# A change to a kernel

A Trainium2 kernel in Tile. Each change is traced through the code before it is run; then its result is given, and at the end why.

## The kernel

This version passes the check below.

~~~python
from contextlib import ExitStack
import concourse.bass as bass
import concourse.tile as tile
from concourse import mybir
from concourse.masks import make_identity
from concourse._compat import with_exitstack
F32 = mybir.dt.float32
U32 = mybir.dt.uint32
AF = mybir.ActivationFunctionType
ALU = mybir.AluOpType
AX = mybir.AxisListType
PSUM = bass.MemoryType.PSUM
DRAM = bass.MemoryType.DRAM
P = 128
EPS = 1e-5
BLK = 16
def _layernorm(nc, small, src, dst, mhalf):
    st = small.tile([P, 6], F32, tag="st", name="st")
    nc.vector.bn_stats(st, src)
    mv = small.tile([P, 2], F32, tag="mv", name="mv")
    nc.vector.bn_aggr(mv, st)
    ve = small.tile([P, 1], F32, tag="ve", name="ve")
    nc.vector.tensor_scalar(ve, mv[:, 1:2], EPS, None, ALU.add)
    rstd = small.tile([P, 1], F32, tag="rstd", name="rstd")
    nc.gpsimd.tensor_tensor(rstd, ve, mhalf, ALU.pow)
    nc.vector.tensor_scalar(dst, src, mv[:, 0:1], rstd, ALU.subtract, ALU.mult)
def _clamp_gate(nc, pool, out, src, mul):
    sgn = pool.tile([P, src.shape[-1]], F32, tag="sgn", name="sgn")
    nc.vector.tensor_scalar(sgn, src, 0.0, 2.0 * mul, ALU.is_ge, ALU.mult)
    mag = pool.tile([P, src.shape[-1]], F32, tag="mag", name="mag")
    nc.scalar.activation(mag, src, AF.Abs)
    nc.vector.tensor_scalar(mag, mag, 0.25, None, ALU.max)
    nc.vector.scalar_tensor_tensor(out, sgn, mul, mag, ALU.subtract, ALU.mult)
def _fp4(nc, work, small, src, dst, n, slope0):
    nb = n // BLK
    blocks = lambda t: t.rearrange("p (b k) -> p b k", k=BLK)
    spread = lambda t: t.unsqueeze(2).to_broadcast([P, nb, BLK])
    magic = float(2**21 + 1)
    am = small.tile([P, nb], F32, tag="am", name="am")
    nc.vector.tensor_reduce(am, blocks(src), AX.X, ALU.max, apply_absolute_value=True)
    sc = small.tile([P, nb], F32, tag="sc", name="sc")
    nc.vector.tensor_scalar(sc, am, 1.0 / 6.0, 1e-12, ALU.mult, ALU.max)
    rs = small.tile([P, nb], F32, tag="rs", name="rs")
    nc.vector.reciprocal(rs, sc)
    xn = work.tile([P, n], F32, tag="xn", name="xn")
    nc.vector.tensor_tensor(blocks(xn), blocks(src), spread(rs), ALU.mult)
    a = work.tile([P, n], F32, tag="a", name="a")
    nc.scalar.activation(a, xn, AF.Abs)
    e = work.tile([P, n], F32, tag="e", name="e")
    nc.scalar.activation(e, a, AF.Identity, bias=slope0, scale=2.2)
    nc.vector.scalar_tensor_tensor(e, a, 2.0, e, ALU.add, ALU.max)
    nc.vector.tensor_scalar(e.bitcast(U32), e.bitcast(U32), 0xFFE00000, None, ALU.bitwise_and)
    nc.vector.scalar_tensor_tensor(xn, e, magic, xn, ALU.mult, ALU.add)
    nc.vector.scalar_tensor_tensor(xn, e, -magic, xn, ALU.mult, ALU.add)
    nc.gpsimd.tensor_tensor(blocks(dst), blocks(xn), spread(sc), ALU.mult)
@with_exitstack
def mamba_then_fp4_ffn(
    ctx: ExitStack,
    tc: tile.TileContext,
    x: bass.AP,
    w_inT: bass.AP,
    w_conv: bass.AP,
    w_xpT: bass.AP,
    w_dtT: bass.AP,
    b_dt: bass.AP,
    a_log: bass.AP,
    d_skip: bass.AP,
    w_outT: bass.AP,
    w_gate: bass.AP,
    w_up: bass.AP,
    w_down: bass.AP,
    c: bass.AP,
    wmod: bass.AP,
    out: bass.AP,
):
    nc = tc.nc
    L, DM = x.shape
    DI = w_outT.shape[0]
    FF = w_gate.shape[0]
    NS = a_log.shape[2]
    RK = w_dtT.shape[0]
    NK = DM // P
    ND = DI // P
    NF = FF // P
    T = 512
    NJ = T // P
    NC = L // T
    NH = 2
    DH = ND // NH
    GN = 2
    NG = NS // GN
    glob = ctx.enter_context(tc.tile_pool(name="glob", bufs=1))
    dram = ctx.enter_context(tc.tile_pool(name="dram", bufs=1, space=DRAM))
    small = ctx.enter_context(tc.tile_pool(name="small", bufs=4))
    ident = glob.tile([P, P], F32, tag="ident", name="ident")
    make_identity(nc, ident)
    mhalf = glob.tile([P, 1], F32, tag="mhalf", name="mhalf")
    nc.gpsimd.memset(mhalf, -0.5)
    slope0 = glob.tile([P, 1], F32, tag="slope0", name="slope0")
    nc.gpsimd.memset(slope0, -1.72)
    sc = glob.tile([P, NK], F32, tag="silu_c", name="silu_c")
    x1 = dram.tile([L, DM], F32, tag="x1", name="x1")
    def mod_rows(pool, psum, wm, scb, idx):
        ps = psum.tile([P, DM], F32, tag="mm", name="mm_mod")
        for k in range(NK):
            nc.tensor.matmul(
                ps, lhsT=scb[:, k, :], rhs=wm[:, k, idx * DM : (idx + 1) * DM],
                start=(k == 0), stop=(k == NK - 1),
            )
        return ps
    def load_mod(pool, half):
        wm = pool.tile([P, NK, 3 * DM], F32, tag="wm", name="wm")
        nc.sync.dma_start(
            wm, wmod[:, half * 3 * DM : (half + 1) * 3 * DM].rearrange("(k p) n -> p k n", p=P)
        )
        scb = pool.tile([P, NK, P], F32, tag="scb", name="scb")
        nc.vector.tensor_copy(scb, sc.unsqueeze(2).to_broadcast([P, NK, P]))
        return wm, scb
    with ExitStack() as ma:
        wp = ma.enter_context(tc.tile_pool(name="wa", bufs=1))
        w_in = wp.tile([P, NK, 2 * DI], F32, tag="w_in", name="w_in")
        w_xp = wp.tile([P, ND, RK + 2 * NS], F32, tag="w_xp", name="w_xp")
        w_dt = wp.tile([RK, DI], F32, tag="w_dt", name="w_dt")
        w_o = wp.tile([P, ND, DM], F32, tag="w_o", name="w_o")
        cw = wp.tile([P, ND, 4], F32, tag="cw", name="cw")
        bdt = wp.tile([P, ND], F32, tag="bdt", name="bdt")
        dsk = wp.tile([P, ND], F32, tag="dsk", name="dsk")
        na = wp.tile([P, ND, NS], F32, tag="na", name="na")
        diag_d = wp.tile([P, ND, P], F32, tag="diag_d", name="diag_d")
        state = wp.tile([P, ND, NS], F32, tag="state", name="state")
        tail = wp.tile([P, ND, 3], F32, tag="tail", name="tail")
        sa = wp.tile([P, NK], F32, tag="sa", name="sa")
        ca1 = wp.tile([P, NK], F32, tag="ca1", name="ca1")
        with tc.tile_pool(name="modp", bufs=1) as mp, tc.tile_pool(
            name="modps", bufs=2, space=PSUM
        ) as mps:
            cc = mp.tile([P, NK], F32, tag="cc", name="cc")
            nc.sync.dma_start(cc, c)
            th = mp.tile([P, NK], F32, tag="th", name="th")
            nc.scalar.activation(th, cc, AF.Tanh, scale=0.5)
            nc.vector.tensor_scalar(cc, cc, 0.5, None, ALU.mult)
            nc.vector.scalar_tensor_tensor(sc, th, 1.0, cc, ALU.add, ALU.mult)
            wm, scb = load_mod(mp, 0)
            nc.scalar.dma_start(w_in, w_inT.rearrange("(k p) n -> p k n", p=P))
            nc.scalar.dma_start(cw, w_conv)
            nc.scalar.dma_start(w_xp, w_xpT.rearrange("(k p) n -> p k n", p=P))
            nc.scalar.dma_start(w_dt, w_dtT)
            nc.scalar.dma_start(bdt, b_dt)
            nc.scalar.dma_start(dsk, d_skip)
            nc.scalar.dma_start(na, a_log)
            nc.scalar.dma_start(w_o, w_outT.rearrange("(k p) n -> p k n", p=P))
            for idx, dst in ((0, sa), (1, ca1)):
                pc = mps.tile([P, NK], F32, tag="pc", name="pc")
                for f in range(NK):
                    for k in range(NK):
                        o = idx * DM + f * P
                        nc.tensor.matmul(
                            pc[:, f : f + 1], lhsT=wm[:, k, o : o + P], rhs=sc[:, k : k + 1],
                            start=(k == 0), stop=(k == NK - 1),
                        )
                if idx == 0:
                    nc.vector.tensor_copy(dst, pc)
                else:
                    nc.vector.tensor_scalar(dst, pc, 1.0, None, ALU.add)
            ga = mp.tile([P, DM], F32, tag="ga", name="ga")
            _clamp_gate(nc, mp, ga, mod_rows(mp, mps, wm, scb, 2), 0.5)
            for d in range(ND):
                nc.gpsimd.tensor_tensor(w_o[:, d, :], w_o[:, d, :], ga, ALU.mult)
        nc.scalar.activation(na, na, AF.Exp)
        nc.vector.tensor_scalar(na, na, -1.0, None, ALU.mult)
        nc.vector.tensor_scalar(cw, cw, 0.5, None, ALU.mult)
        for d in range(ND):
            nc.vector.tensor_scalar(diag_d[:, d, :], ident, dsk[:, d : d + 1], None, ALU.mult)
        nc.gpsimd.memset(state, 0.0)
        nc.gpsimd.memset(tail, 0.0)
        xp = ma.enter_context(tc.tile_pool(name="xp", bufs=2 * NJ))
        s1 = ma.enter_context(tc.tile_pool(name="s1", bufs=1))
        s2 = ma.enter_context(tc.tile_pool(name="s2", bufs=2))
        xcp = ma.enter_context(tc.tile_pool(name="xcp", bufs=2 * ND))
        zp = ma.enter_context(tc.tile_pool(name="zp", bufs=DH))
        scr = ma.enter_context(tc.tile_pool(name="scr", bufs=2, space=DRAM))
        pmm = ma.enter_context(tc.tile_pool(name="pmm", bufs=2, space=PSUM))
        pda = ma.enter_context(tc.tile_pool(name="pda", bufs=2, space=PSUM))
        py = ma.enter_context(tc.tile_pool(name="py", bufs=DH, space=PSUM))
        chunks = {}
        def mm_tile(name):
            return pmm.tile([P, T], F32, tag="mm", name=name)
        def front(ci):
            st = chunks[ci] = {"x": [], "xc": []}
            for j in range(NJ):
                xt = xp.tile([P, DM], F32, tag="x", name=f"x_{ci}_{j}")
                nc.sync.dma_start(xt, x[ci * T + j * P : ci * T + (j + 1) * P, :])
                st["x"].append(xt)
            hT = s2.tile([P, NK, T], F32, tag="hT", name=f"hT_{ci}")
            st["hT"] = hT
            yield
            for j in range(NJ):
                xh = s2.tile([P, DM], F32, tag="xh", name=f"xh_{ci}_{j}")
                _layernorm(nc, small, st["x"][j], xh, mhalf)
                pt = mm_tile(f"pt_{ci}_{j}")
                for k in range(NK):
                    nc.tensor.transpose(pt[:, k * P : (k + 1) * P], xh[:, k * P : (k + 1) * P], ident)
                for k in range(NK):
                    nc.scalar.activation(
                        hT[:, k, j * P : (j + 1) * P], pt[:, k * P : (k + 1) * P],
                        AF.Identity, bias=sa[:, k : k + 1], scale=ca1[:, k : k + 1],
                    )
                yield
            for d in range(ND):
                pi = mm_tile(f"pi_{ci}_{d}")
                for k in range(NK):
                    nc.tensor.matmul(
                        pi, lhsT=w_in[:, k, d * P : (d + 1) * P], rhs=hT[:, k, :],
                        start=(k == 0), stop=(k == NK - 1),
                    )
                raw = s2.tile([P, T + 3], F32, tag="raw", name=f"raw_{ci}_{d}")
                nc.gpsimd.tensor_copy(raw[:, 0:3], tail[:, d, :])
                nc.scalar.activation(raw[:, 3 : T + 3], pi, AF.Copy)
                nc.gpsimd.tensor_copy(tail[:, d, :], raw[:, T : T + 3])
                v = s2.tile([P, T], F32, tag="v", name=f"v_{ci}_{d}")
                nc.vector.tensor_scalar(v, raw[:, 3 : T + 3], cw[:, d, 3:4], None, ALU.mult)
                for k in (2, 1, 0):
                    nc.vector.scalar_tensor_tensor(
                        v, raw[:, k : k + T], cw[:, d, k : k + 1], v, ALU.mult, ALU.add
                    )
                nc.scalar.activation(raw[:, 0:T], v, AF.Tanh)
                xc = xcp.tile([P, T], F32, tag="xc", name=f"xc_{ci}_{d}")
                nc.vector.scalar_tensor_tensor(xc, raw[:, 0:T], 1.0, v, ALU.add, ALU.mult)
                st["xc"].append(xc)
                yield
            pb = mm_tile(f"pb_{ci}")
            for d in range(ND):
                nc.tensor.matmul(
                    pb[: RK + 2 * NS, :], lhsT=w_xp[:, d, :], rhs=st["xc"][d],
                    start=(d == 0), stop=(d == ND - 1),
                )
            dbc = s1.tile([RK + 2 * NS, T], F32, tag="dbc", name=f"dbc_{ci}")
            nc.scalar.activation(dbc, pb[: RK + 2 * NS, :], AF.Copy)
            bc = scr.tile([2 * NS, T], F32, tag="bc", name=f"bc_{ci}")
            nc.sync.dma_start(bc, dbc[RK:, :])
            st["dbc"], st["bc"] = dbc, bc
            yield
        def prep(s):
            ci, h = divmod(s, NH)
            dbc = chunks[ci]["dbc"]
            delta = s2.tile([P, DH, T], F32, tag="delta", name=f"delta_{s}")
            pos = s1.tile([P, DH, T], F32, tag="pos", name=f"pos_{s}")
            for i in range(DH):
                d = h * DH + i
                pd = mm_tile(f"pd_{s}_{i}")
                nc.tensor.matmul(
                    pd, lhsT=w_dt[:, d * P : (d + 1) * P], rhs=dbc[:RK, :], start=True, stop=True
                )
                nc.scalar.activation(delta[:, i, :], pd, AF.Abs, bias=bdt[:, d : d + 1])
                nc.vector.tensor_scalar(
                    pos[:, i, :], pd, bdt[:, d : d + 1], 0.0, ALU.add, ALU.max
                )
            nc.scalar.activation(delta, delta, AF.Exp, scale=-1.0)
            for i in range(DH):
                e1 = s1.tile([P, T], F32, tag="e1", name=f"e1_{s}_{i}")
                nc.vector.tensor_scalar(e1, delta[:, i, :], 1.0, None, ALU.add)
                nc.vector.scalar_tensor_tensor(
                    e1, e1, 1.0, delta[:, i, :], ALU.subtract, ALU.subtract
                )
                nc.gpsimd.tensor_tensor(pos[:, i, :], pos[:, i, :], e1, ALU.subtract)
            nc.scalar.activation(delta, delta, AF.Ln, bias=1.0)
            for i in range(DH):
                nc.gpsimd.tensor_tensor(delta[:, i, :], delta[:, i, :], pos[:, i, :], ALU.add)
            return delta
        def start(s, i, delta):
            ci, h = divmod(s, NH)
            d = h * DH + i
            st = chunks[ci]
            xc = st["xc"][d]
            y = py.tile([P, T], F32, tag="y", name=f"y_{s}_{i}")
            nc.tensor.matmul(y, lhsT=diag_d[:, d, :], rhs=xc, start=True, stop=False)
            nc.vector.tensor_tensor(xc, delta[:, i, :], xc, ALU.mult)
            pz = mm_tile(f"pz_{s}_{i}")
            for k in range(NK):
                o = DI + d * P
                nc.tensor.matmul(
                    pz, lhsT=w_in[:, k, o : o + P], rhs=st["hT"][:, k, :],
                    start=(k == 0), stop=(k == NK - 1),
                )
            z = zp.tile([P, T], F32, tag="z", name=f"z_{s}_{i}")
            nc.scalar.activation(z, pz, AF.Tanh, scale=0.5)
            nc.vector.scalar_tensor_tensor(z, z, 1.0, pz, ALU.add, ALU.mult)
            return y, z
        def load_bc(s, g):
            ci = s // NH
            t = s2.tile([P, 2, GN, T], F32, tag="bcb", name=f"bcb_{s}_{g}")
            src = chunks[ci]["bc"].rearrange("(b n) t -> b n t", b=2)[:, g * GN : (g + 1) * GN, :]
            nc.sync.dma_start(t, src.partition_broadcast(P))
            return t
        def scan(s, g, i, bct, delta, y):
            ci, h = divmod(s, NH)
            d = h * DH + i
            du = chunks[ci]["xc"][d]
            db = s2.tile([P, GN, T], F32, tag="db", name=f"db_{s}_{g}_{i}")
            nc.gpsimd.tensor_tensor(
                db, bct[:, 0], du.unsqueeze(1).to_broadcast([P, GN, T]), ALU.mult
            )
            hs = s2.tile([P, GN, T], F32, tag="hs", name=f"hs_{s}_{g}_{i}")
            for q in range(GN):
                n = g * GN + q
                da = pda.tile([P, T], F32, tag="da", name=f"da_{s}_{n}_{i}")
                nc.scalar.activation(da, delta[:, i, :], AF.Exp, scale=na[:, d, n : n + 1])
                nc.vector.tensor_tensor_scan(
                    hs[:, q, :], da, db[:, q, :], state[:, d, n : n + 1], ALU.mult, ALU.add
                )
            nc.scalar.activation(
                state[:, d, g * GN : (g + 1) * GN], hs[:, :, T - 1], AF.Copy
            )
            nc.vector.tensor_tensor(hs, hs, bct[:, 1], ALU.mult)
            for q in range(GN):
                nc.tensor.matmul(
                    y, lhsT=ident, rhs=hs[:, q, :], start=False,
                    stop=(g == NG - 1 and q == GN - 1),
                )
        def finish(ci):
            st = chunks.pop(ci)
            for j in range(NJ):
                po = mm_tile(f"po_{ci}_{j}")
                for d in range(ND):
                    nc.tensor.matmul(
                        po, lhsT=st["xc"][d][:, j * P : (j + 1) * P], rhs=w_o[:, d, :],
                        start=(d == 0), stop=(d == ND - 1),
                    )
                xt = st["x"][j]
                nc.vector.tensor_tensor(xt, xt, po, ALU.add)
                nc.sync.dma_start(x1[ci * T + j * P : ci * T + (j + 1) * P, :], xt)
        NSTEP = NH * NC
        for _ in front(0):
            pass
        cur_delta = prep(0)
        cur = [start(0, i, cur_delta) for i in range(DH)]
        steps, total, done = None, NJ + ND + 2, 0
        PREP = NG // 2
        slots = NG * (NH - 1) + PREP
        for s in range(NSTEP):
            ci, h = divmod(s, NH)
            if h == 0 and ci + 1 < NC:
                steps, done = front(ci + 1), 0
            nxt_delta, nxt = None, []
            for g in range(NG):
                slot = h * NG + g
                if g == PREP and s + 1 < NSTEP:
                    nxt_delta = prep(s + 1)
                bct = load_bc(s, g)
                for i in range(DH):
                    scan(s, g, i, bct, cur_delta, cur[i][0])
                    if g == NG - 1:
                        d = h * DH + i
                        yt = chunks[ci]["xc"][d]
                        nc.vector.tensor_tensor(yt, cur[i][1], cur[i][0], ALU.mult)
                        if s + 1 < NSTEP:
                            nxt.append(start(s + 1, i, nxt_delta))
                if steps is not None:
                    want = min(total, -(-total * (slot + 1) // slots))
                    while done < want:
                        next(steps)
                        done += 1
            if h == NH - 1:
                finish(ci)
            cur, cur_delta = nxt, nxt_delta
    with ExitStack() as fa:
        wq = fa.enter_context(tc.tile_pool(name="wq", bufs=1))
        wg = wq.tile([P, NK, FF], F32, tag="wg", name="wg")
        wu = wq.tile([P, NK, FF], F32, tag="wu", name="wu")
        wd = wq.tile([P, NF, DM], F32, tag="wd", name="wd")
        sb = wq.tile([P, DM], F32, tag="sb", name="sb")
        cb1 = wq.tile([P, DM], F32, tag="cb1", name="cb1")
        work = fa.enter_context(tc.tile_pool(name="fwork", bufs=2))
        fsm = fa.enter_context(tc.tile_pool(name="fsm", bufs=3))
        io = fa.enter_context(tc.tile_pool(name="fio", bufs=3))
        ptp = fa.enter_context(tc.tile_pool(name="ptp", bufs=2, space=PSUM))
        pgu = fa.enter_context(tc.tile_pool(name="pgu", bufs=2, space=PSUM))
        pdn = fa.enter_context(tc.tile_pool(name="pdn", bufs=2, space=PSUM))
        def transposed(src, nblk, put):
            for b0 in range(0, nblk, 4):
                nb = min(4, nblk - b0)
                pt = ptp.tile([P, 4, P], F32, tag="mm", name="pt")
                for b in range(nb):
                    nc.tensor.transpose(pt[:, b, :], src[:, (b0 + b) * P : (b0 + b + 1) * P], ident)
                put(b0, nb, pt)
        with tc.tile_pool(name="fmod", bufs=1) as mp:
            wm, scb = load_mod(mp, 1)
            nc.vector.tensor_copy(sb, mod_rows(mp, ptp, wm, scb, 0))
            nc.vector.tensor_scalar(cb1, mod_rows(mp, ptp, wm, scb, 1), 1.0, None, ALU.add)
            gb = mp.tile([P, DM], F32, tag="gb", name="gb")
            _clamp_gate(nc, mp, gb, mod_rows(mp, ptp, wm, scb, 2), 1.0)
            for wsrc, wdst in ((w_gate, wg), (w_up, wu)):
                for r in range(NF):
                    raw = work.tile([P, FF], F32, tag="h", name="wraw")
                    nc.sync.dma_start(raw[:, :DM], wsrc[r * P : (r + 1) * P, :])
                    q = work.tile([P, DM], F32, tag="xq", name="wq_q")
                    _fp4(nc, work, fsm, raw[:, :DM], q, DM, slope0)
                    transposed(q, NK, lambda b0, nb, pt: nc.scalar.activation(
                        wdst[:, b0 : b0 + nb, r * P : (r + 1) * P], pt[:, :nb, :], AF.Copy))
            for r in range(NK):
                raw = work.tile([P, FF], F32, tag="h", name="wraw")
                nc.sync.dma_start(raw, w_down[r * P : (r + 1) * P, :])
                q = work.tile([P, FF], F32, tag="q", name="wq_q")
                _fp4(nc, work, fsm, raw, q, FF, slope0)
                transposed(q, NF, lambda b0, nb, pt: nc.vector.tensor_tensor(
                    wd[:, b0 : b0 + nb, r * P : (r + 1) * P], pt[:, :nb, :],
                    gb[:, r * P : (r + 1) * P].unsqueeze(1).to_broadcast([P, nb, P]), ALU.mult))
        NT = L // P
        NCH = [(o, min(512, FF - o)) for o in range(0, FF, 512)]
        def head(t):
            xt = io.tile([P, DM], F32, tag="x1", name=f"x1_{t}")
            nc.sync.dma_start(xt, x1[t * P : (t + 1) * P, :])
            h2 = work.tile([P, DM], F32, tag="h2", name=f"h2_{t}")
            _layernorm(nc, small, xt, h2, mhalf)
            nc.gpsimd.tensor_tensor(h2, h2, cb1, ALU.mult)
            nc.gpsimd.tensor_tensor(h2, h2, sb, ALU.add)
            q = work.tile([P, DM], F32, tag="xq", name=f"xq_{t}")
            _fp4(nc, work, fsm, h2, q, DM, slope0)
            return xt, q
        def up(t, q):
            qT = work.tile([P, NK, P], F32, tag="xqT", name=f"xqT_{t}")
            transposed(q, NK, lambda b0, nb, pt: nc.scalar.activation(
                qT[:, b0 : b0 + nb, :], pt[:, :nb, :], AF.Copy))
            hb = work.tile([P, FF], F32, tag="h", name=f"h_{t}")
            for o, w in NCH:
                pg = pgu.tile([P, 512], F32, tag="pg", name=f"pg_{t}_{o}")
                pu = pgu.tile([P, 512], F32, tag="pu", name=f"pu_{t}_{o}")
                for ps, wt in ((pg, wg), (pu, wu)):
                    for k in range(NK):
                        nc.tensor.matmul(
                            ps[:, :w], lhsT=qT[:, k, :], rhs=wt[:, k, o : o + w],
                            start=(k == 0), stop=(k == NK - 1),
                        )
                g = work.tile([P, 512], F32, tag="g", name=f"g_{t}_{o}")
                nc.scalar.activation(g[:, :w], pg[:, :w], AF.Silu)
                nc.vector.tensor_tensor(hb[:, o : o + w], g[:, :w], pu[:, :w], ALU.mult)
            hq = work.tile([P, FF], F32, tag="q", name=f"hq_{t}")
            _fp4(nc, work, fsm, hb, hq, FF, slope0)
            return hq
        def down(t, xt, hq):
            hT = work.tile([P, NF, P], F32, tag="hqT", name=f"hqT_{t}")
            transposed(hq, NF, lambda b0, nb, pt: nc.scalar.activation(
                hT[:, b0 : b0 + nb, :], pt[:, :nb, :], AF.Copy))
            po = pdn.tile([P, DM], F32, tag="po", name=f"po2_{t}")
            for f in range(NF):
                nc.tensor.matmul(
                    po, lhsT=hT[:, f, :], rhs=wd[:, f, :], start=(f == 0), stop=(f == NF - 1)
                )
            nc.vector.tensor_tensor(xt, xt, po, ALU.add)
            nc.sync.dma_start(out[t * P : (t + 1) * P, :], xt)
        nxt, pend = head(0), None
        for t in range(NT):
            xt, q = nxt
            if t + 1 < NT:
                nxt = head(t + 1)
            hq = up(t, q)
            if pend is not None:
                down(*pend)
            pend = (t, xt, hq)
        down(*pend)
def kernel(**inputs):
    import numpy as _np
    import concourse.bacc as _bacc
    import concourse.tile as _tile
    from concourse import mybir as _mybir
    from concourse.bass_utils import run_bass_kernel_spmd as _run
    a = {k[3:]: _np.asarray(v) for k, v in inputs.items()}
    x = a["attn_x"]
    cols = lambda v: v.reshape((-1, 128) + v.shape[1:]).swapaxes(0, 1)
    laid = {
        "x": x[0],
        "w_inT": a["attn_W_in"].T,
        "w_conv": cols(a["attn_W_conv"][:, 0, :]),
        "w_xpT": a["attn_W_xproj"].T,
        "w_dtT": a["attn_W_dt"].T,
        "b_dt": cols(a["attn_b_dt"]),
        "a_log": cols(a["attn_A_log"]),
        "d_skip": cols(a["attn_D"]),
        "w_outT": a["attn_W_out"].T,
        "w_gate": a["ffn_w_gate"],
        "w_up": a["ffn_w_up"],
        "w_down": a["ffn_w_down"],
        "c": cols(a["c"][0]),
        "wmod": a["wmod"],
    }
    nc = _bacc.Bacc("TRN2", target_bir_lowering=False, num_devices=1)
    arrays, args = {}, []
    for name, v in laid.items():
        v = _np.ascontiguousarray(v)
        arrays[f"in_{name}_dram"] = v
        args.append(nc.dram_tensor(f"in_{name}_dram", v.shape, _mybir.dt.from_np(v.dtype), kind="ExternalInput").ap())
    args.append(nc.dram_tensor("out_0_dram", laid["x"].shape, _mybir.dt.from_np(_np.dtype("float32")), kind="ExternalOutput").ap())
    with _tile.TileContext(nc) as tc:
        mamba_then_fp4_ffn(tc, *args)
    r = _run(nc, [arrays], core_ids=[0])
    return r.results[0]["out_0_dram"].reshape(x.shape)
~~~

## The check

Each version is built for the chip and then run in the instruction-level simulator with its race detector on. The run must end, and the outputs must be finite and agree with the reference within bounds. A version can fail by a data race, a semaphore race, a deadlock, NaN or inf, wrong values, a read of memory that it has not written, or a refusal by the build. The simulator fills memory that was never written with NaN and refuses most reads of bytes that still belong to an earlier tile. Tile gives a tile its slot at its first write; tiles of one tag take their slots in the order in which the code first writes them, while other ready work may be reordered; a deadlock over slots is found when the kernel is built.

## Change 1, to the kernel above

~~~diff
--- before.py
+++ after.py
@@ -85,7 +85,7 @@
     T = 512
     NJ = T // P
     NC = L // T
-    NH = 2
+    NH = 4
     DH = ND // NH
     GN = 2
     NG = NS // GN
@@ -173,196 +173,244 @@
             nc.vector.tensor_scalar(diag_d[:, d, :], ident, dsk[:, d : d + 1], None, ALU.mult)
         nc.gpsimd.memset(state, 0.0)
         nc.gpsimd.memset(tail, 0.0)
-        xp = ma.enter_context(tc.tile_pool(name="xp", bufs=2 * NJ))
         s1 = ma.enter_context(tc.tile_pool(name="s1", bufs=1))
         s2 = ma.enter_context(tc.tile_pool(name="s2", bufs=2))
-        xcp = ma.enter_context(tc.tile_pool(name="xcp", bufs=2 * ND))
-        zp = ma.enter_context(tc.tile_pool(name="zp", bufs=DH))
+        xp = ma.enter_context(tc.tile_pool(name="xp", bufs=3))
+        xcp = ma.enter_context(tc.tile_pool(name="xcp", bufs=2 * ND + 4))
+        dup = ma.enter_context(tc.tile_pool(name="dup", bufs=2 * DH))
+        zp = ma.enter_context(tc.tile_pool(name="zp", bufs=2 * DH + 1))
+        bcp = ma.enter_context(tc.tile_pool(name="bcp", bufs=3))
         scr = ma.enter_context(tc.tile_pool(name="scr", bufs=2, space=DRAM))
-        pmm = ma.enter_context(tc.tile_pool(name="pmm", bufs=2, space=PSUM))
-        pda = ma.enter_context(tc.tile_pool(name="pda", bufs=2, space=PSUM))
+        pmm = ma.enter_context(tc.tile_pool(name="pmm", bufs=1, space=PSUM))
+        pcv = ma.enter_context(tc.tile_pool(name="pcv", bufs=1, space=PSUM))
+        pda = ma.enter_context(tc.tile_pool(name="pda", bufs=GN, space=PSUM))
+        ph = ma.enter_context(tc.tile_pool(name="ph", bufs=1, space=PSUM))
         py = ma.enter_context(tc.tile_pool(name="py", bufs=DH, space=PSUM))
-        chunks = {}
+        SLOT_S = NG * DH
+        SLOT_C = NH * SLOT_S
+        NSLOT = NC * SLOT_C
+        hT, xcs, bcd, dbcs, deltas, dus, zs, ys, bct, xts, pend = ({} for _ in range(11))
+        events = {}
+        def at(slot, fn, *args, late=False):
+            events.setdefault((slot, late), []).append((fn, args))
+        def run(slot, late):
+            for fn, args in events.pop((slot, late), ()):
+                fn(*args)
         def mm_tile(name):
             return pmm.tile([P, T], F32, tag="mm", name=name)
-        def front(ci):
-            st = chunks[ci] = {"x": [], "xc": []}
-            for j in range(NJ):
-                xt = xp.tile([P, DM], F32, tag="x", name=f"x_{ci}_{j}")
-                nc.sync.dma_start(xt, x[ci * T + j * P : ci * T + (j + 1) * P, :])
-                st["x"].append(xt)
-            hT = s2.tile([P, NK, T], F32, tag="hT", name=f"hT_{ci}")
-            st["hT"] = hT
-            yield
-            for j in range(NJ):
-                xh = s2.tile([P, DM], F32, tag="xh", name=f"xh_{ci}_{j}")
-                _layernorm(nc, small, st["x"][j], xh, mhalf)
-                pt = mm_tile(f"pt_{ci}_{j}")
-                for k in range(NK):
-                    nc.tensor.transpose(pt[:, k * P : (k + 1) * P], xh[:, k * P : (k + 1) * P], ident)
-                for k in range(NK):
-                    nc.scalar.activation(
-                        hT[:, k, j * P : (j + 1) * P], pt[:, k * P : (k + 1) * P],
-                        AF.Identity, bias=sa[:, k : k + 1], scale=ca1[:, k : k + 1],
-                    )
-                yield
-            for d in range(ND):
-                pi = mm_tile(f"pi_{ci}_{d}")
-                for k in range(NK):
-                    nc.tensor.matmul(
-                        pi, lhsT=w_in[:, k, d * P : (d + 1) * P], rhs=hT[:, k, :],
-                        start=(k == 0), stop=(k == NK - 1),
-                    )
-                raw = s2.tile([P, T + 3], F32, tag="raw", name=f"raw_{ci}_{d}")
-                nc.gpsimd.tensor_copy(raw[:, 0:3], tail[:, d, :])
-                nc.scalar.activation(raw[:, 3 : T + 3], pi, AF.Copy)
-                nc.gpsimd.tensor_copy(tail[:, d, :], raw[:, T : T + 3])
-                v = s2.tile([P, T], F32, tag="v", name=f"v_{ci}_{d}")
-                nc.vector.tensor_scalar(v, raw[:, 3 : T + 3], cw[:, d, 3:4], None, ALU.mult)
-                for k in (2, 1, 0):
-                    nc.vector.scalar_tensor_tensor(
-                        v, raw[:, k : k + T], cw[:, d, k : k + 1], v, ALU.mult, ALU.add
-                    )
-                nc.scalar.activation(raw[:, 0:T], v, AF.Tanh)
-                xc = xcp.tile([P, T], F32, tag="xc", name=f"xc_{ci}_{d}")
-                nc.vector.scalar_tensor_tensor(xc, raw[:, 0:T], 1.0, v, ALU.add, ALU.mult)
-                st["xc"].append(xc)
-                yield
-            pb = mm_tile(f"pb_{ci}")
-            for d in range(ND):
+        def load_x(k, j, key):
+            xt = xp.tile([P, DM], F32, tag="x", name=f"x{key}_{k}_{j}")
+            nc.sync.dma_start(xt, x[k * T + j * P : k * T + (j + 1) * P, :])
+            xts[key, k, j] = xt
+        def norm(k, j):
+            xh = s2.tile([P, DM], F32, tag="xh", name=f"xh_{k}_{j}")
+            _layernorm(nc, small, xts.pop(("n", k, j)), xh, mhalf)
+            pend["xh", k, j] = xh
+        def norm_t(k, j):
+            if j == 0:
+                hT[k] = s2.tile([P, NK, T], F32, tag="hT", name=f"hT_{k}")
+            xh = pend.pop(("xh", k, j))
+            pt = mm_tile(f"pt_{k}_{j}")
+            for f in range(NK):
+                nc.tensor.transpose(pt[:, f * P : (f + 1) * P], xh[:, f * P : (f + 1) * P], ident)
+            for f in range(NK):
+                nc.scalar.activation(
+                    hT[k][:, f, j * P : (j + 1) * P], pt[:, f * P : (f + 1) * P],
+                    AF.Identity, bias=sa[:, f : f + 1], scale=ca1[:, f : f + 1],
+                )
+        def in_proj(k, o, ps):
+            for f in range(NK):
                 nc.tensor.matmul(
-                    pb[: RK + 2 * NS, :], lhsT=w_xp[:, d, :], rhs=st["xc"][d],
+                    ps, lhsT=w_in[:, f, o : o + P], rhs=hT[k][:, f, :],
+                    start=(f == 0), stop=(f == NK - 1),
+                )
+        def conv_mm(k, d):
+            v = pcv.tile([P, T], F32, tag="cv", name=f"cv_{k}_{d}")
+            in_proj(k, d * P, v)
+            pend["v", k, d] = v
+        def conv_raw(k, d):
+            v = pend["v", k, d]
+            raw = s2.tile([P, T + 3], F32, tag="raw", name=f"raw_{k}_{d}")
+            nc.gpsimd.tensor_copy(raw[:, 0:3], tail[:, d, :])
+            nc.scalar.activation(raw[:, 3 : T + 3], v, AF.Copy)
+            nc.gpsimd.tensor_copy(tail[:, d, :], raw[:, T : T + 3])
+            nc.scalar.activation(v, v, AF.Copy, scale=cw[:, d, 3:4])
+            pend["raw", k, d] = raw
+        def conv_tap(k, d, i):
+            v, raw = pend["v", k, d], pend["raw", k, d]
+            nc.vector.scalar_tensor_tensor(
+                v, raw[:, i : i + T], cw[:, d, i : i + 1], v, ALU.mult, ALU.add
+            )
+        def conv_act(k, d):
+            nc.scalar.activation(pend["raw", k, d][:, 0:T], pend["v", k, d], AF.Tanh)
+        def conv_out(k, d):
+            v, raw = pend.pop(("v", k, d)), pend.pop(("raw", k, d))
+            xc = xcp.tile([P, T], F32, tag="xc", name=f"xc_{k}_{d}")
+            nc.vector.scalar_tensor_tensor(xc, raw[:, 0:T], 1.0, v, ALU.add, ALU.mult)
+            xcs[k, d] = xc
+        def x_proj(k, half):
+            if half == 0:
+                pend["pb", k] = mm_tile(f"pb_{k}")
+            pb = pend["pb", k]
+            for d in range(half * (ND // 2), (half + 1) * (ND // 2)):
+                nc.tensor.matmul(
+                    pb[: RK + 2 * NS, :], lhsT=w_xp[:, d, :], rhs=xcs[k, d],
                     start=(d == 0), stop=(d == ND - 1),
                 )
-            dbc = s1.tile([RK + 2 * NS, T], F32, tag="dbc", name=f"dbc_{ci}")
+        def x_proj_out(k):
+            pb = pend.pop(("pb", k))
+            dbc = s1.tile([RK + 2 * NS, T], F32, tag="dbc", name=f"dbc_{k}")
             nc.scalar.activation(dbc, pb[: RK + 2 * NS, :], AF.Copy)
-            bc = scr.tile([2 * NS, T], F32, tag="bc", name=f"bc_{ci}")
+            bc = scr.tile([2 * NS, T], F32, tag="bc", name=f"bc_{k}")
             nc.sync.dma_start(bc, dbc[RK:, :])
-            st["dbc"], st["bc"] = dbc, bc
-            yield
-        def prep(s):
-            ci, h = divmod(s, NH)
-            dbc = chunks[ci]["dbc"]
-            delta = s2.tile([P, DH, T], F32, tag="delta", name=f"delta_{s}")
-            pos = s1.tile([P, DH, T], F32, tag="pos", name=f"pos_{s}")
+            dbcs[k], bcd[k] = dbc, bc
+        def prep(k, h):
+            delta = s2.tile([P, DH, T], F32, tag="delta", name=f"delta_{k}_{h}")
             for i in range(DH):
                 d = h * DH + i
-                pd = mm_tile(f"pd_{s}_{i}")
+                pd = mm_tile(f"pd_{k}_{d}")
                 nc.tensor.matmul(
-                    pd, lhsT=w_dt[:, d * P : (d + 1) * P], rhs=dbc[:RK, :], start=True, stop=True
-                )
-                nc.scalar.activation(delta[:, i, :], pd, AF.Abs, bias=bdt[:, d : d + 1])
-                nc.vector.tensor_scalar(
-                    pos[:, i, :], pd, bdt[:, d : d + 1], 0.0, ALU.add, ALU.max
-                )
-            nc.scalar.activation(delta, delta, AF.Exp, scale=-1.0)
-            for i in range(DH):
-                e1 = s1.tile([P, T], F32, tag="e1", name=f"e1_{s}_{i}")
-                nc.vector.tensor_scalar(e1, delta[:, i, :], 1.0, None, ALU.add)
-                nc.vector.scalar_tensor_tensor(
-                    e1, e1, 1.0, delta[:, i, :], ALU.subtract, ALU.subtract
-                )
-                nc.gpsimd.tensor_tensor(pos[:, i, :], pos[:, i, :], e1, ALU.subtract)
-            nc.scalar.activation(delta, delta, AF.Ln, bias=1.0)
-            for i in range(DH):
-                nc.gpsimd.tensor_tensor(delta[:, i, :], delta[:, i, :], pos[:, i, :], ALU.add)
-            return delta
-        def start(s, i, delta):
-            ci, h = divmod(s, NH)
+                    pd, lhsT=w_dt[:, d * P : (d + 1) * P], rhs=dbcs[k][:RK, :], start=True, stop=True
+                )
+                nc.scalar.activation(delta[:, i, :], pd, AF.Softplus, bias=bdt[:, d : d + 1])
+            deltas[k, h] = delta
+        def make_du(k, h, i):
+            du = dup.tile([P, T], F32, tag="du", name=f"du_{k}_{h}_{i}")
+            nc.gpsimd.tensor_tensor(du, deltas[k, h][:, i, :], xcs[k, h * DH + i], ALU.mult)
+            dus[k, h, i] = du
+        def z_mm(k, d):
+            pz = mm_tile(f"pz_{k}_{d}")
+            in_proj(k, DI + d * P, pz)
+            pend["z", k, d] = pz
+        def z_act(k, d):
+            z = zp.tile([P, T], F32, tag="z", name=f"z_{k}_{d}")
+            nc.scalar.activation(z, pend["z", k, d], AF.Tanh, scale=0.5)
+            zs[k, d] = z
+        def z_out(k, d):
+            nc.vector.scalar_tensor_tensor(
+                zs[k, d], zs[k, d], 1.0, pend.pop(("z", k, d)), ALU.add, ALU.mult
+            )
+        def skip(k, d):
+            nc.tensor.matmul(ys[k, d], lhsT=diag_d[:, d, :], rhs=xcs[k, d], start=False, stop=False)
+        def gate(k, d):
+            nc.vector.tensor_tensor(xcs[k, d], zs.pop((k, d)), ys.pop((k, d)), ALU.mult)
+        def out_mm(k, j, half):
+            if half == 0:
+                pend["po", k, j] = mm_tile(f"po_{k}_{j}")
+            for d in range(half * (ND // 2), (half + 1) * (ND // 2)):
+                nc.tensor.matmul(
+                    pend["po", k, j], lhsT=xcs[k, d][:, j * P : (j + 1) * P], rhs=w_o[:, d, :],
+                    start=(d == 0), stop=(d == ND - 1),
+                )
+        def out_add(k, j):
+            xt = xts.pop(("r", k, j))
+            nc.vector.tensor_tensor(xt, xt, pend.pop(("po", k, j)), ALU.add)
+            nc.sync.dma_start(x1[k * T + j * P : k * T + (j + 1) * P, :], xt)
+        def where(slot):
+            k, r = divmod(slot, SLOT_C)
+            h, r = divmod(r, SLOT_S)
+            g, i = divmod(r, DH)
+            return k, h, g, i
+        def load_bc(n):
+            k, h, g, _ = where(n * DH)
+            t = bcp.tile([P, 2, GN, T], F32, tag="bcb", name=f"bcb_{n}")
+            src = bcd[k].rearrange("(b n) t -> b n t", b=2)[:, g * GN : (g + 1) * GN, :]
+            nc.sync.dma_start(t, src.partition_broadcast(P))
+            bct[n] = t
+        def make_db(slot):
+            k, h, g, i = where(slot)
+            db = s2.tile([P, GN, T], F32, tag="db", name=f"db_{slot}")
+            nc.gpsimd.tensor_tensor(
+                db, bct[slot // DH][:, 0], dus[k, h, i].unsqueeze(1).to_broadcast([P, GN, T]), ALU.mult
+            )
+            pend["db", slot] = db
+        def make_da(slot, q):
+            k, h, g, i = where(slot)
+            d, n = h * DH + i, g * GN + q
+            da = pda.tile([P, T], F32, tag="da", name=f"da_{slot}_{q}")
+            nc.scalar.activation(da, deltas[k, h][:, i, :], AF.Exp, scale=na[:, d, n : n + 1])
+            pend["da", slot, q] = da
+        def unit(slot):
+            k, h, g, i = where(slot)
             d = h * DH + i
-            st = chunks[ci]
-            xc = st["xc"][d]
-            y = py.tile([P, T], F32, tag="y", name=f"y_{s}_{i}")
-            nc.tensor.matmul(y, lhsT=diag_d[:, d, :], rhs=xc, start=True, stop=False)
-            nc.vector.tensor_tensor(xc, delta[:, i, :], xc, ALU.mult)
-            pz = mm_tile(f"pz_{s}_{i}")
-            for k in range(NK):
-                o = DI + d * P
-                nc.tensor.matmul(
-                    pz, lhsT=w_in[:, k, o : o + P], rhs=st["hT"][:, k, :],
-                    start=(k == 0), stop=(k == NK - 1),
-                )
-            z = zp.tile([P, T], F32, tag="z", name=f"z_{s}_{i}")
-            nc.scalar.activation(z, pz, AF.Tanh, scale=0.5)
-            nc.vector.scalar_tensor_tensor(z, z, 1.0, pz, ALU.add, ALU.mult)
-            return y, z
-        def load_bc(s, g):
-            ci = s // NH
-            t = s2.tile([P, 2, GN, T], F32, tag="bcb", name=f"bcb_{s}_{g}")
-            src = chunks[ci]["bc"].rearrange("(b n) t -> b n t", b=2)[:, g * GN : (g + 1) * GN, :]
-            nc.sync.dma_start(t, src.partition_broadcast(P))
-            return t
-        def scan(s, g, i, bct, delta, y):
-            ci, h = divmod(s, NH)
-            d = h * DH + i
-            du = chunks[ci]["xc"][d]
-            db = s2.tile([P, GN, T], F32, tag="db", name=f"db_{s}_{g}_{i}")
-            nc.gpsimd.tensor_tensor(
-                db, bct[:, 0], du.unsqueeze(1).to_broadcast([P, GN, T]), ALU.mult
-            )
-            hs = s2.tile([P, GN, T], F32, tag="hs", name=f"hs_{s}_{g}_{i}")
+            db = pend.pop(("db", slot))
+            hs = ph.tile([P, GN, T], F32, tag="hs", name=f"hs_{slot}")
             for q in range(GN):
                 n = g * GN + q
-                da = pda.tile([P, T], F32, tag="da", name=f"da_{s}_{n}_{i}")
-                nc.scalar.activation(da, delta[:, i, :], AF.Exp, scale=na[:, d, n : n + 1])
                 nc.vector.tensor_tensor_scan(
-                    hs[:, q, :], da, db[:, q, :], state[:, d, n : n + 1], ALU.mult, ALU.add
-                )
-            nc.scalar.activation(
-                state[:, d, g * GN : (g + 1) * GN], hs[:, :, T - 1], AF.Copy
-            )
-            nc.vector.tensor_tensor(hs, hs, bct[:, 1], ALU.mult)
+                    hs[:, q, :], pend.pop(("da", slot, q)), db[:, q, :], state[:, d, n : n + 1],
+                    ALU.mult, ALU.add,
+                )
+            if slot + 1 < NSLOT:
+                make_db(slot + 1)
+                make_da(slot + 1, 0)
+            nc.scalar.activation(state[:, d, g * GN : (g + 1) * GN], hs[:, :, T - 1], AF.Copy)
+            for q in range(1, GN):
+                if slot + 1 < NSLOT:
+                    make_da(slot + 1, q)
+            run(slot, True)
+            hc = s2.tile([P, GN, T], F32, tag="hc", name=f"hc_{slot}")
+            nc.vector.tensor_tensor(hc, hs, bct[slot // DH][:, 1], ALU.mult)
+            if g == 0:
+                ys[k, d] = py.tile([P, T], F32, tag="y", name=f"y_{k}_{d}")
             for q in range(GN):
                 nc.tensor.matmul(
-                    y, lhsT=ident, rhs=hs[:, q, :], start=False,
+                    ys[k, d], lhsT=ident, rhs=hc[:, q, :], start=(g == 0 and q == 0),
                     stop=(g == NG - 1 and q == GN - 1),
                 )
-        def finish(ci):
-            st = chunks.pop(ci)
+            if i == DH - 1:
+                del bct[slot // DH]
+        for k in range(NC):
+            b = (k - 1) * SLOT_C
             for j in range(NJ):
-                po = mm_tile(f"po_{ci}_{j}")
-                for d in range(ND):
-                    nc.tensor.matmul(
-                        po, lhsT=st["xc"][d][:, j * P : (j + 1) * P], rhs=w_o[:, d, :],
-                        start=(d == 0), stop=(d == ND - 1),
-                    )
-                xt = st["x"][j]
-                nc.vector.tensor_tensor(xt, xt, po, ALU.add)
-                nc.sync.dma_start(x1[ci * T + j * P : ci * T + (j + 1) * P, :], xt)
-        NSTEP = NH * NC
-        for _ in front(0):
-            pass
-        cur_delta = prep(0)
-        cur = [start(0, i, cur_delta) for i in range(DH)]
-        steps, total, done = None, NJ + ND + 2, 0
-        PREP = NG // 2
-        slots = NG * (NH - 1) + PREP
-        for s in range(NSTEP):
-            ci, h = divmod(s, NH)
-            if h == 0 and ci + 1 < NC:
-                steps, done = front(ci + 1), 0
-            nxt_delta, nxt = None, []
-            for g in range(NG):
-                slot = h * NG + g
-                if g == PREP and s + 1 < NSTEP:
-                    nxt_delta = prep(s + 1)
-                bct = load_bc(s, g)
+                at(b - 14 + 3 * j - 4, load_x, k, j, "n")
+                at(b - 14 + 3 * j, norm, k, j, late=True)
+                at(b - 14 + 3 * j + 2, norm_t, k, j)
+            for d in range(ND):
+                o = b + 6 * d
+                at(o, conv_mm, k, d)
+                at(o + 1, conv_raw, k, d, late=True)
+                for i, tap in enumerate((2, 1, 0)):
+                    at(o + 2 + i, conv_tap, k, d, tap, late=True)
+                at(o + 4, conv_act, k, d, late=True)
+                at(o + 5, conv_out, k, d, late=True)
+            at(b + 48, x_proj, k, 0)
+            at(b + 49, x_proj, k, 1)
+            at(b + 49, x_proj_out, k, late=True)
+            e = k * SLOT_C
+            for h, o in enumerate((-8, 11, 26, 42)):
+                at(e + o, prep, k, h, late=True)
                 for i in range(DH):
-                    scan(s, g, i, bct, cur_delta, cur[i][0])
-                    if g == NG - 1:
-                        d = h * DH + i
-                        yt = chunks[ci]["xc"][d]
-                        nc.vector.tensor_tensor(yt, cur[i][1], cur[i][0], ALU.mult)
-                        if s + 1 < NSTEP:
-                            nxt.append(start(s + 1, i, nxt_delta))
-                if steps is not None:
-                    want = min(total, -(-total * (slot + 1) // slots))
-                    while done < want:
-                        next(steps)
-                        done += 1
-            if h == NH - 1:
-                finish(ci)
-            cur, cur_delta = nxt, nxt_delta
+                    at(e + o + 2 + i, make_du, k, h, i, late=True)
+                    at(e + h * SLOT_S + 4 + i, skip, k, h * DH + i)
+                    at(e + (h + 1) * SLOT_S + i, gate, k, h * DH + i, late=True)
+            for d, o in enumerate((-3, 5, 20, 23, 28, 31, 34, 37)):
+                at(e + o, z_mm, k, d)
+                at(e + o + 1, z_act, k, d, late=True)
+                at(e + o + 2, z_out, k, d, late=True)
+            e += SLOT_C
+            for j, o in enumerate((2, 8, 13, 17)):
+                at(e + o - 2, load_x, k, j, "r")
+                at(e + o, out_mm, k, j, 0)
+                at(e + o + 1, out_mm, k, j, 1)
+                at(e + o + 2, out_add, k, j, late=True)
+        with tc.manual_schedule():
+            first, last = min(events)[0], max(events)[0]
+            for slot in range(first, last + 1):
+                run(slot, False)
+                if slot == -2:
+                    load_bc(0)
+                    load_bc(1)
+                if slot == -1:
+                    make_db(0)
+                    for q in range(GN):
+                        make_da(0, q)
+                if 0 <= slot < NSLOT:
+                    if slot % DH == 0 and slot // DH + 2 < NSLOT // DH:
+                        load_bc(slot // DH + 2)
+                    unit(slot)
+                else:
+                    run(slot, True)
     with ExitStack() as fa:
         wq = fa.enter_context(tc.tile_pool(name="wq", bufs=1))
         wg = wq.tile([P, NK, FF], F32, tag="wg", name="wg")
~~~

### Trace

1. The diff, in order.
 - `NH = 4`: DH, the `py` depth and every half index change.
 - Pools: `xp` 3, `xcp` 2*ND+4, new `dup` 2*DH, `zp` 2*DH+1, `bcp` 3; PSUM `pmm` 1, `pcv` 1, `pda` GN, `ph` 1, `py` DH.
 - `front`, `prep`, `start` and `finish` become small functions put into `events` by slot; `scan` becomes `unit`, `make_db` and `make_da`, called directly.
 - Softplus becomes one `AF.Softplus`; tap 3 becomes an ACT copy in place in PSUM; `hs` moves to PSUM with `hc` in SBUF; the skip matmul comes after the first scans.
 - The loop runs all slots under `tc.manual_schedule()`.

2. Sizes. The z tuple has 8 offsets and the prep tuple 4, so ND=8, NH=4, DH=2. Conv for d=7 ends at b+42+5=b+47 and `x_proj` is at b+48; prep offsets 11, 26, 42 precede half boundaries 16, 32, 48. That fits NG=8, SLOT_S=16, SLOT_C=64. The transposes fit a 512-column tile, so NK is at most 4.

3. PSUM banks: pmm 1, pcv 1, pda 2, ph [P,2,512] F32 = 4 KiB = 2, py 2. The sum is 8 and fits. SBUF with NK=4 and RK+2*NS=64: weights about 59 KiB, s1 2, s2 2*(2+8+2+4+4+4)=48, xp 6, xcp 40, dup 8, zp 10, bcp 24, about 198 KiB with small tiles, under roughly 208.

4. Operands. The scan reads `da` in PSUM and `db` in SBUF; the taps read `raw` in SBUF and `v` in PSUM; `hc` takes `hs` from PSUM and `bct` from SBUF; the gate takes z from SBUF and y from PSUM. The Trainium skill's PSUM page allows VectorE one tensor input from PSUM, and each has one. GpSimd touches only `du`, `db`, `raw` and `tail`, all in SBUF. PSUM writes are all F32.

5. Are names written before they are read in the lead-in? For k=0, b=-64: the x load for j=0 is at -82, norm at -78, norm_t at -76, and conv d=0 at -64. `x_proj` at -16 and -15 follows conv_out d=7 at -17. Prep is at -8, du at -6 and -5, `load_bc` at -2, `make_db(0)` at -1. Every name exists by then.

6. Does the y accumulation hold? `ys` is created at g=0 with `start=True`; `skip` is at half offset 4+i, where g=2 and i matches, without start; stop comes at g=7. One group per bank, in order. The gate for the previous half runs in `run(slot, True)` before the new `py.tile`, so slot 16 frees y(0) before y(2) takes its place. This closes.

7. Rotation elsewhere. delta, 2 buffers: h=2 is written at 26, h=0 was last read by slot 14's `make_da(15)`. du, 4: h=2 at 28, after h=0 ends. hT, 2: hT[k+2] at e+52, last read of hT[k] at e+37. xc, 20: xc(k+2,4) at e+93 takes the place of xc(k,0), last read at e+82. z: at most four live around 38. x tiles: 46..50, 49..53, 52..56, 55..59, then 0..4, 6..10, 11..15, 15..19, never more than two. bcb: n, n+1, n+2 in three. dbc, 1: rewritten at 49 after prep h=3 at 42. cv, 1: released at o+5, next at o+6. These fit.

8. The tag `mm` now has one buffer, so lifetimes that overlap in code order can deadlock. Per chunk, modulo 64:
 - out_mm early to out_add late: 2..4, 8..10, 13..15, 17..19.
 - z_mm early to z_out late: 5..7, 20..22, 23..25, 28..30, 31..33, 34..36, 37..39, and offset -3, which is 61..63.
 - prep, late and closed within one slot: 11, 26, 42, 56.
 - x_proj: 48..49.
 - norm_t, early: b-14+3j+2 = b-12, b-9, b-6, b-3, which is 52, 55, 58, 61.
 All are disjoint except slot 61, which holds both a z start and a norm_t.

9. Which goes first in slot 61? Take absolute slot -3. `at(e + o, z_mm, k, d)` with k=0, d=0 gives -3, early. `at(b - 14 + 3 * j + 2, norm_t, k, j)` with k=1, j=3, b=0 gives -3, early. Both append to `events[(-3, False)]`. The outer loop registers k=0 entirely before k=1, so `z_mm(0,0)` runs before `norm_t(1,3)`. This needs NC of at least 2; the chunk machinery implies it, though L is not printed.

10. Consequence. `z_mm(0,0)` first writes pz and takes the only `mm` buffer. Next in code, `norm_t(1,3)` first writes pt by `nc.tensor.transpose`, which needs pz released. The readers of pz are `z_act` at -2 late and `z_out` at -1 late. Both come later in the code.

11. Could the readers go ahead? In ACT order the `AF.Identity` evacuations of pt in norm_t(1,3) come before z_act's Tanh. They need the transpose, the transpose needs pz released, and that needs the Tanh. If the code order is kept, the cycle is complete. A freely reordering scheduler could pull the ready Tanh and `z_out` ahead; the loop stands under `tc.manual_schedule()`, whose body is not printed, but whose name and the hand-placed slots indicate that the written order is kept. The same collision recurs at 61, 125 and so on while a chunk k+2 exists.

12. Remaining places. Softplus mathematically replaces the old max/abs/log form; the Trainium skill does not say whether a table carries it. Tap 3 scales v after `raw` is copied from v, both on ACT, so the values agree with the old chain. The state copy reads `hs` before the next scan of that channel. No numeric fault appears.

13. Forecast. The first thing met should be the slot cycle on the single `mm` buffer at slot -3, found while building and independent of data. The residual doubts are the Softplus table and how strictly the manual schedule keeps order. A deadlock is expected.

Verdict before the run: it deadlocks (chance of passing: 12 in 100).

### Result

The version deadlocked.

~~~text
DeadlockException: Deadlock detected!
Tile db_2_590 (needed by I-591, InstTensorTensor from kernel.py::323) is waiting for a slot of tag 'db' of pool 's2' (bufs=2); all of that tag's slots are held by db_0_558, db_1_575.
Tile bcb_3_607 (needed by I-608, InstDMACopy from kernel.py::318) is waiting for a slot of tag 'bcb' of pool 'bcp' (bufs=3); all of that tag's slots are held by bcb_0_552, bcb_1_554, bcb_2_570.
Tile pt_1_3_543 (needed by I-544, InstMatmult from kernel.py::215) is waiting for a slot of tag 'mm' of pool 'pmm' (bufs=1); all of that tag's slots are held by pz_0_0_538.
If the tiles on a line above must be live at the same time, raise bufs= for their tag or give some of them another tag.
  line 541, in kernel: with _tile.TileContext(nc) as tc:
~~~

## Trying a fix

Steps 8 to 11 found it: `pt_1_3_543` of `norm_t(1, 3)` waits for the only `mm` slot, held by `pz_0_0_538` of `z_mm(0, 0)`. Lines `db_2` and `bcb_3` follow behind blocked queues. The first z offset must start after slot -3 and finish before slot 2.

~~~diff
--- before.py
+++ after.py
@@ -385,5 +385,5 @@
                     at(e + h * SLOT_S + 4 + i, skip, k, h * DH + i)
                     at(e + (h + 1) * SLOT_S + i, gate, k, h * DH + i, late=True)
-            for d, o in enumerate((-3, 5, 20, 23, 28, 31, 34, 37)):
+            for d, o in enumerate((-2, 5, 20, 23, 28, 31, 34, 37)):
                 at(e + o, z_mm, k, d)
                 at(e + o + 1, z_act, k, d, late=True)
~~~

With offset -2, pz lives from slot -2 early to slot 0 late. `norm_t(k + 1, 3)` has written its `ACT` evacuations at -3, and `out_mm` begins at 2, so every `mm` lifetime is disjoint at each chunk boundary. The gate needs z only at 16, and no pool grows. What remains is what the build stop hid: support and accuracy of `AF.Softplus`, and the in-place scaled copy in PSUM. Chance of passing: 80 in 100.

The patched version passed the check.

The run confirms that moving the first z offset to -2 ends the cycle and that no second fault of the check was hidden. The patched version was not run on a chip. It cures the fault with one constant and undoes none of the change. "must start after slot -3" is too strong: starting in -3 after `norm_t` has emptied its tile, or moving `norm_t`, would serve. The `db` and `bcb` reading stays an inference.

## Why change 1 failed

Where each engine's written order is kept, as in this loop, a tag with one buffer deadlocks when the last read of the old tile stands on its engine behind work that needs the new one. The rule comes from `bufs=1` on `pmm` and from the build's slot rule. Before the change three things protected these lines: `pmm` had two buffers, `front`, `prep`, `start` and `finish` each emitted the last read of an `mm` tile before asking for the next one, and the loop did not stand under `tc.manual_schedule()`. Splitting the z work over three slots removed the second protection.

On a chip. The build stops while the instructions are being ordered, so no program exists and nothing reaches a chip.

The trace in hindsight. The forecast was right. Steps 8 to 10 decided it, by tabulating the `mm` lifetimes and reading the registration order.
Step 7, "last read at e+82": xc(k,0) belongs to half 0 of `out_mm`, so its last read is at e+64+17 = e+81. The rotation still closes against e+93.
Step 4, "GpSimd touches only `du`, `db`, `raw` and `tail`": it also reads `deltas`, `xcs` and `bct`, and `_layernorm` uses it for `rstd`; all are in SBUF.
Step 11 rested on a guess about `tc.manual_schedule()`; the deadlock bears it out. Step 3 rested on assumed shapes; the pass shows only that the pools fit.
The Softplus doubt is settled for this check, since the patched version keeps `AF.Softplus` and passed. The trace named no second fault, and the run showed none.

To carry over. When a change cuts a shared tag to one buffer and places work by hand in fixed slots, list every tile's first write and last read modulo the period. When the order is kept, no tile's first write may fall between another's first write and last read if that read stands on its engine behind work that needs the new tile. Where two meet in one slot, read the registration order to see whether one stays open across the other.
